# Tile-grained output stores, a two-step finish for the last group across TensorE, VectorE and SyncE, and a smaller weight-load window

A Trainium2 kernel in raw Bass, reviewed for correctness before it was run.

## The reference

~~~python
import numpy as np
import jax
import jax.numpy as jnp
def _softmax(x, axis=-1):
    return jax.nn.softmax(x, axis=axis)
def _gelu(x):
    return jax.nn.gelu(x, approximate=True)
def _silu(x):
    return jax.nn.silu(x)
def _sigmoid(x):
    return jax.nn.sigmoid(x)
def _layernorm(x, axis=-1, eps=1e-05):
    m = jnp.mean(x, axis=axis, keepdims=True)
    v = jnp.var(x, axis=axis, keepdims=True)
    return (x - m) / jnp.sqrt(v + eps)
def _scatter_add(tgt, idx, src, axis=0):
    return tgt.at[idx].add(src)
def _segment_sum(src, seg, n):
    return jax.ops.segment_sum(src, seg, n)
kernel_name = 'mk_cond_resid_d1_seqx_r4_9cdeb0'
def setup_inputs(seed: int=0):
    np.random.seed(seed)
    _w = jnp.asarray
    def _rec_inputs():
        import jax
        import jax.numpy as jnp
        _rk = jax.random.key(seed)
        x = -0.0003929 + 0.9999 * jax.random.normal(jax.random.fold_in(_rk, 1), (64, 64, 256), jnp.float32)
        _lenS = 64 - jax.random.randint(jax.random.fold_in(_rk, 7), (64,), 0, max(1, 64 // 4) + 1, jnp.int32)
        _lenS2 = 64 - jax.random.randint(jax.random.fold_in(_rk, 8), (64,), 0, max(1, 64 // 4) + 1, jnp.int32)
        itok_B_0_63 = jax.random.randint(jax.random.fold_in(_rk, 11), (64,), 0, 64, jnp.int32)
        return (x, itok_B_0_63)
    x, itok_B_0_63 = _rec_inputs()
    def _L0_cond_setup():
        import jax, jax.numpy as jnp
        import numpy as np
        NUM_CATEGORIES = 64
        INPUT_DIM = 256
        HIDDEN_DIM = 256
        B = 64
        S = 64
        key = jax.random.key(seed)
        kx, kc, kw = jax.random.split(key, 3)
        x = jax.random.normal(kx, (B, S, INPUT_DIM), dtype=jnp.float32)
        cat_ids = jax.random.randint(kc, (B,), 0, NUM_CATEGORIES, dtype=jnp.int32)
        W = 0.02 * jax.random.normal(kw, (NUM_CATEGORIES, INPUT_DIM, HIDDEN_DIM), dtype=jnp.float32)
        b = jnp.zeros((NUM_CATEGORIES, HIDDEN_DIM), dtype=jnp.float32)
        return {'x': x, 'cat_ids': cat_ids, 'W': W, 'b': b}
    _L0_cond_all = _L0_cond_setup()
    _L0_cond_in = {k: v for k, v in _L0_cond_all.items() if k in ('W', 'b')}
    del _L0_cond_all
    return {'x': x, 'itok_B_0_63': itok_B_0_63, 'L0_cond_W': _L0_cond_in['W'], 'L0_cond_b': _L0_cond_in['b']}
def reference(x, itok_B_0_63, L0_cond_W, L0_cond_b):
    import jax
    import jax.numpy as jnp
    def _L0_cond_ref(x, cat_ids, W, b):
        import jax, jax.numpy as jnp
        import numpy as np
        NUM_CATEGORIES = 64
        INPUT_DIM = 256
        HIDDEN_DIM = 256
        B = 64
        S = 64
        selected_W = W[cat_ids]
        selected_b = b[cat_ids]
        out = jnp.einsum('bsd,bdh->bsh', x, selected_W) + selected_b[:, None, :]
        return out
    x = x + _L0_cond_ref(x, itok_B_0_63, L0_cond_W, L0_cond_b)
    return x
_drawn_inputs = setup_inputs
def setup_inputs(seed=0):
    import zlib
    import numpy as np
    out = dict(_drawn_inputs(seed))
    spreads = {'L0_cond_b': (0.0, 0.1)}
    factors = {}
    for name, (base, spread) in spreads.items():
        noise = np.random.default_rng([zlib.crc32(name.encode()), seed]).standard_normal(out[name].shape)
        drawn = base * np.exp(spread * noise) if base else spread * noise
        out[name] = jnp.asarray(drawn.astype(out[name].dtype))
    for name, factor in factors.items():
        out[name] = (out[name] * factor).astype(out[name].dtype)
    return out
~~~

## The kernel before

This version passed the check below.

~~~python
import concourse.bass as bass
from concourse import mybir
from contextlib import ExitStack
def conditional_residual(nc, x, cat_ids, w, bias, out):
    f32, bf16, i32 = mybir.dt.float32, mybir.dt.bfloat16, mybir.dt.int32
    ALU = mybir.AluOpType
    ACT = mybir.ActivationFunctionType
    P = 128
    B, S, D = x.shape
    C, _, H = w.shape
    E = D // P
    PAIR = P // S
    TILES = 2
    G = PAIR * TILES
    GROUPS = B // G
    RING = 4
    PASSES = GROUPS // RING
    SLOTS = 2
    IN_FLIGHT = 10
    OUTS = 3 * RING
    EARLY = (GROUPS - OUTS) // (PASSES - 2)
    PARTS = 3
    BAND = 32
    BANDS = B // BAND
    x_dram = x.rearrange("(g t b) s d -> g (b s) t d", t=TILES, b=PAIR)
    out_dram = out.rearrange("(n b) s d -> (b s) n d", b=PAIR)
    w_dram = w.rearrange("c (p e) h -> c p (e h)", e=E)
    with ExitStack() as ctx:
        def sb(name, shape, dt):
            return ctx.enter_context(nc.sbuf_tensor(name, shape, dt))
        def ps(name, shape, dt):
            return ctx.enter_context(nc.psum_tensor(name, shape, dt))
        def sem(name):
            return ctx.enter_context(nc.semaphore(name))
        w_sb = sb("w_sb", [P, C * E * H], f32)
        w_ring = sb("w_ring", [P, RING, G, E, H], f32)
        x_sb = sb("x_sb", [P, RING, TILES, D], f32)
        xt_sb = sb("xt_sb", [P, SLOTS, TILES, E, P], f32)
        out_sb = sb("out_sb", [P, OUTS * TILES * H], f32)
        ids_all = sb("ids_all", [C, B], i32)
        ids_col = sb("ids_col", [B, 1], i32)
        first_row = sb("first_row", [1, B], i32)
        after = sb("after", [B, B], f32)
        earlier = sb("earlier", [B, B], f32)
        repeats = sb("repeats", [B, B], bf16)
        ones_col = sb("ones_col", [B, 1], bf16)
        category = sb("category", [C, 1], f32)
        off_diagonal = sb("off_diagonal", [P, P], f32)
        ident = sb("ident", [P, P], f32)
        table = sb("table", [C, H], f32)
        has_category = sb("has_category", [C, BANDS, PARTS, BAND], f32)
        rest = out_sb[0:PARTS * BAND, 0:BANDS * H].rearrange("p (n h) -> p n h", n=BANDS)
        low = out_sb[0:PARTS * BAND, BANDS * H:2 * BANDS * H].rearrange("p (n h) -> p n h", n=BANDS)
        mid = sb("mid", [PARTS * BAND, BANDS, H], bf16)
        bias_parts = sb("bias_parts", [PARTS * BAND, BANDS, H], bf16)
        off_band = sb("off_band", [PARTS * BAND, BAND], f32)
        own_rows = sb("own_rows", [PARTS * BAND, BAND, S], bf16)
        xt_ps = [ps(f"xt_ps{n}", [P, TILES, E, P], f32) for n in range(SLOTS)]
        out_ps = [ps(f"out_ps{n}", [P, TILES, H], f32) for n in range(RING)]
        count_ps = ps("count_ps", [1, 512], f32)
        gather_ps = ps("gather_ps", [PARTS * BAND, BANDS, H], f32)
        ids_loaded = sem("ids_loaded")
        ids_col_loaded = sem("ids_col_loaded")
        table_loaded = sem("table_loaded")
        after_made = sem("after_made")
        off_diagonal_made = sem("off_diagonal_made")
        off_band_made = sem("off_band_made")
        category_made = sem("category_made")
        earlier_made = sem("earlier_made")
        ident_made = sem("ident_made")
        own_rows_made = sem("own_rows_made")
        repeats_made = sem("repeats_made")
        counted = sem("counted")
        first_made = sem("first_made")
        has_category_made = sem("has_category_made")
        bias_gathered = sem("bias_gathered")
        split_step = sem("split_step")
        bias_split = sem("bias_split")
        x_loaded = [sem(f"x_loaded{k}") for k in range(RING)]
        w_loaded = [sem(f"w_loaded{n}") for n in range(RING * G)]
        w_copied = [sem("w_copied_by_act"), sem("w_copied_by_dve")]
        transposed = sem("transposed")
        xt_ready = sem("xt_ready")
        multiplied = sem("multiplied")
        added = sem("added")
        early_stored = sem("early_stored")
        late_stored = sem("late_stored")
        block = ctx.enter_context(nc.Block())
        def passes(eng, *stages):
            def one(i, is_first, is_last):
                for k in range(RING):
                    for ahead, do in stages:
                        over, at = divmod(k + ahead, RING)
                        if not (is_last and over):
                            do(i + over, at, is_first and not over, is_last)
            for ahead, do in stages:
                for k in range(ahead):
                    do(0, k, True, False)
            one(0, True, False)
            with eng.Fori(1, PASSES - 1) as i:
                one(i, False, False)
            one(PASSES - 1, False, True)
        def values(eng, row, start, n, top):
            return nc.values_load_multi_w_load_instructions(
                row[0:1, bass.ds(start, n)], engines=[eng.engine], min_val=0, max_val=top,
                skip_runtime_bounds_check_because="category numbers are below C by the reference's contract")[1]
        def result(i, k):
            return results(i * RING + k, 1)
        def results(m, n):
            size = n * TILES * H
            return out_sb[:, bass.ds((m % (OUTS // n)) * size, size)].rearrange("p (t h) -> p t h", h=H)
        def store(eng, m, n, done):
            eng.dma_start(out_dram[:, bass.ds(m * (n * TILES), n * TILES), :], results(m, n)).then_inc(done, 16)
        def slot(cat):
            return w_sb[:, bass.ds(cat * (E * H), E * H)]
        def copy_weights(eng, copy, mine, i, k, first):
            if first and k == 0:
                eng.wait_ge(ids_loaded, 16)
            cats = values(eng, ids_all, (i * RING + k) * G, G, C - 1)
            if not first:
                eng.wait_ge(multiplied, (i - 1) * RING + k + 1)
            for n in range(G):
                eng.wait_ge(w_loaded[k * G + n], 16 * (i + 1))
                if n % 2 == mine:
                    copy(w_ring[:, k, n].rearrange("p e h -> p (e h)"), slot(cats[n])).then_inc(w_copied[mine], 1)
        @block.sync
        def _(sp):
            sp.dma_start(ids_all[:, :], cat_ids.rearrange("(o b) -> o b", o=1).to_broadcast([C, B])).then_inc(ids_loaded, 16)
            sp.dma_start(ids_col[:, :], cat_ids.rearrange("(b o) -> b o", o=1)).then_inc(ids_col_loaded, 16)
            for k in range(1, RING):
                sp.dma_start(x_sb[:, k], x_dram[k]).then_inc(x_loaded[k], 16)
            def load_weights(i, n, cat, **cond):
                over, at = divmod(n - IN_FLIGHT, RING * G)
                if over == 0:
                    sp.wait_ge(w_loaded[at], 16 * (i + 1))
                elif not isinstance(i, int):
                    sp.wait_ge(w_loaded[at], 16 * i)
                sp.dma_start(slot(cat), w_dram[bass.ds(cat, 1)].rearrange("c p f -> (c p) f"), **cond).then_inc(w_loaded[n], 16)
            sp.wait_ge(ids_loaded, 16)
            cats = values(sp, ids_all, 0, G, C - 1)
            load_weights(0, 0, cats[0])
            cats += values(sp, ids_all, G, (RING - 1) * G, C - 1)
            sp.wait_ge(first_made, 1)
            firsts = values(sp, first_row, 0, RING * G, 1)
            for n in range(1, RING * G):
                load_weights(0, n, cats[n], cond=firsts[n])
            with sp.Fori(1, PASSES) as i:
                cats = values(sp, ids_all, i * (RING * G), RING * G, C - 1)
                firsts = values(sp, first_row, i * (RING * G), RING * G, 1)
                for n in range(RING * G):
                    load_weights(i, n, cats[n], cond=firsts[n])
            with sp.Fori((GROUPS - OUTS) // 2, GROUPS // 2 - 1) as m:
                sp.wait_ge(added, m * 2 + 2)
                store(sp, m, 2, late_stored)
            for g in range(GROUPS - 2, GROUPS):
                sp.wait_ge(added, g + 1)
                store(sp, g, 1, late_stored)
            sp.wait_ge(late_stored, 16 * (OUTS // 2 + 1))
        @block.scalar
        def _(act):
            act.dma_start(x_sb[:, 0], x_dram[0]).then_inc(x_loaded[0], 16)
            act.dma_start(table[:, :], bias).then_inc(table_loaded, 16)
            def copy(dst, src):
                return nc.scalar.activation(dst, src, ACT.Copy)
            def copy_transposes(i, k, first, last):
                act.wait_ge(transposed, i * RING + k + 1)
                if not (first and k < SLOTS):
                    act.wait_ge(multiplied, i * RING + k - SLOTS + 1)
                copy(xt_sb[:, k % SLOTS], xt_ps[k % SLOTS][:]).then_inc(xt_ready, 1)
            def copy_own(i, k, first, last):
                copy_weights(act, copy, 0, i, k, first)
            def transfers(i, k, first, last):
                g = i * RING + k
                if not (first and k == 0) and not (last and k > 0):
                    act.wait_ge(added, g)
                    at = (k + RING - 1) % RING
                    act.dma_start(x_sb[:, at], x_dram[bass.ds(g + RING - 1, 1)].rearrange("g p t d -> (g p) t d")).then_inc(x_loaded[at], 16)
                if not first and not last and (k + 1) % (RING // EARLY) == 0:
                    store(act, (i - 1) * EARLY + k // (RING // EARLY), 1, early_stored)
            passes(act, (1, copy_transposes), (0, transfers), (2, copy_own))
            act.wait_ge(early_stored, 16 * (GROUPS - OUTS))
        @block.gpsimd
        def _(pool):
            def count(out, columns, step, multiplier):
                return nc.gpsimd.iota(out, pattern=[[step, columns]], base=0, channel_multiplier=multiplier,
                                      allow_small_or_imprecise_dtypes=True)
            count(off_diagonal[:], P, -1, 1).then_inc(off_diagonal_made, 1)
            count(after[:], B, 1, -1).then_inc(after_made, 1)
            count(category[:], 1, 0, 1).then_inc(category_made, 1)
            for part in range(PARTS):
                if part == 0:
                    pool.wait_ge(category_made, 1)
                else:
                    pool.wait_ge(off_band_made, part)
                count(off_band[part * BAND:(part + 1) * BAND, :], BAND, -1, 1).then_inc(off_band_made, 1)
        @block.vector
        def _(dve):
            nc.vector.memset(ones_col[:], 1.0)
            dve.wait_ge(off_diagonal_made, 1)
            nc.vector.tensor_scalar(ident[:], off_diagonal[:], 0.0, None, ALU.is_equal).then_inc(ident_made, 1)
            dve.wait_ge(after_made, 1)
            nc.vector.tensor_scalar(earlier[:], after[:], 0.0, None, ALU.is_gt).then_inc(earlier_made, 1)
            dve.wait_ge(off_band_made, PARTS)
            nc.vector.tensor_scalar(own_rows[:], off_band[:].unsqueeze(2).to_broadcast([PARTS * BAND, BAND, S]),
                                    0.0, None, ALU.is_equal).then_inc(own_rows_made, 1)
            dve.wait_ge(earlier_made, 1)
            dve.wait_ge(ids_loaded, 16)
            dve.wait_ge(ids_col_loaded, 16)
            nc.vector.scalar_tensor_tensor(out=repeats[:], in0=ids_all[0:B, :], scalar=ids_col[:, 0:1], in1=earlier[:],
                                           op0=ALU.is_equal, op1=ALU.mult).then_inc(repeats_made, 1)
            dve.wait_ge(category_made, 1)
            for part in range(PARTS):
                last = nc.vector.tensor_scalar(has_category[:, :, part, :], ids_all[0:C, :].rearrange("c (n b) -> c n b", b=BAND),
                                               category[:, 0:1], None, ALU.is_equal)
            last.then_inc(has_category_made, 1)
            dve.wait_ge(counted, 1)
            nc.vector.tensor_scalar(first_row[:], count_ps[0:1, 0:B], 0.0, None, ALU.is_equal).then_inc(first_made, 1)
            def split_bias():
                dve.wait_ge(bias_gathered, 1)
                nc.vector.tensor_copy(bias_parts[:], gather_ps[:]).then_inc(split_step, 1)
                dve.wait_ge(split_step, 1)
                nc.vector.tensor_tensor(rest, gather_ps[:], bias_parts[:], ALU.subtract).then_inc(split_step, 1)
                dve.wait_ge(split_step, 2)
                nc.vector.tensor_copy(mid[:], rest).then_inc(split_step, 1)
                dve.wait_ge(split_step, 3)
                nc.vector.tensor_tensor(low, rest, mid[:], ALU.subtract).then_inc(split_step, 1)
                nc.vector.tensor_copy(bias_parts[BAND:2 * BAND], mid[BAND:2 * BAND])
                dve.wait_ge(split_step, 4)
                nc.vector.tensor_copy(bias_parts[2 * BAND:3 * BAND], low[2 * BAND:3 * BAND]).then_inc(bias_split, 1)
            def copy_own(i, k, first, last):
                copy_weights(dve, nc.vector.tensor_copy, 1, i, k, first)
                if first and k == 0:
                    split_bias()
            def add_x(i, k, first, last):
                dve.wait_ge(multiplied, i * RING + k + 1)
                if last:
                    dve.wait_ge(early_stored, 16 * (GROUPS - OUTS))
                nc.vector.tensor_tensor(result(i, k), out_ps[k][:], x_sb[:, k], ALU.add).then_inc(added, 1)
            passes(dve, (1, copy_own), (0, add_x))
        @block.tensor
        def _(pe):
            def transpose_x(i, k, first, last):
                g = i * RING + k
                pe.wait_ge(x_loaded[k], 16 * (i + 1))
                if not (first and k < SLOTS):
                    pe.wait_ge(xt_ready, g - SLOTS + 1)
                for t in range(TILES):
                    for e in range(E):
                        last = nc.tensor.transpose(xt_ps[k % SLOTS][:, t, e, :], x_sb[:, k, t, e::E], ident[:])
                last.then_inc(transposed, 1)
            def products(i, k, first, last):
                g = i * RING + k
                if not first:
                    pe.wait_ge(added, (i - 1) * RING + k + 1)
                pe.wait_ge(xt_ready, g + 1)
                for t in range(TILES):
                    for half in range(2):
                        pe.wait_ge(w_copied[half], g * TILES + t + 1)
                    for e in range(E):
                        for b in range(PAIR):
                            nc.tensor.matmul(out_ps[k][b * S:(b + 1) * S, t, :], xt_sb[:, k % SLOTS, t, e, b * S:(b + 1) * S],
                                             w_ring[:, k, t * PAIR + b, e, :],
                                             start=(t == 0 and e == 0), stop=False, skip_group_check=True)
                if first and k == 0:
                    pe.wait_ge(own_rows_made, 1)
                    pe.wait_ge(bias_split, 1)
                for t in range(TILES):
                    tile = g * TILES + t
                    band, at = tile // (BAND // PAIR), tile % (BAND // PAIR)
                    done = nc.tensor.matmul(out_ps[k][:, t, :], own_rows[:, bass.ds(at * PAIR, PAIR), :], bias_parts[:, band, :],
                                            start=False, stop=True, skip_group_check=True)
                done.then_inc(multiplied, 1)
            pe.wait_ge(repeats_made, 1)
            nc.tensor.matmul(count_ps[0:1, 0:B], ones_col[:], repeats[:], start=True, stop=True).then_inc(counted, 1)
            pe.wait_ge(has_category_made, 1)
            pe.wait_ge(table_loaded, 16)
            for n in range(BANDS):
                last = nc.tensor.matmul(gather_ps[:, n, :], has_category[:, n].rearrange("c p b -> c (p b)"), table[:],
                                        start=(n == 0), stop=True, skip_group_check=True)
            last.then_inc(bias_gathered, 1)
            pe.wait_ge(ident_made, 1)
            passes(pe, (1, transpose_x), (0, products))
_INS = ["x", "itok_B_0_63", "L0_cond_W", "L0_cond_b"]
def kernel(**inputs):
    import numpy as np
    import concourse.bacc as bacc
    from concourse import mybir as mb
    from concourse.bass_utils import run_bass_kernel_spmd
    nc = bacc.Bacc("TRN2", target_bir_lowering=False, num_devices=1)
    arrays, args = {}, []
    for name in _INS:
        a = np.ascontiguousarray(inputs[name])
        arrays[f"in_{name}"] = a
        args.append(nc.dram_tensor(f"in_{name}", a.shape, mb.dt.from_np(a.dtype), kind="ExternalInput").ap())
    shape, dtype = inputs["x"].shape, np.dtype("float32")
    out = nc.dram_tensor("out", shape, mb.dt.from_np(dtype), kind="ExternalOutput").ap()
    conditional_residual(nc, *args, out)
    return run_bass_kernel_spmd(nc, [arrays], core_ids=[0]).results[0]["out"]
~~~

## The change

The change shortens the tail of the kernel. In the last group, TensorE finishes tile 0 with its bias and signals, so VectorE can add x and SyncE can store that tile while TensorE multiplies tile 1. To allow this, `results` and `store` now count in tiles instead of groups, and the last group is stored as two single-tile DMAs. The number of weight loads in flight goes from 10 to 9.

~~~diff
--- before.py
+++ after.py
@@ -15,9 +15,9 @@
     GROUPS = B // G
     RING = 4
     PASSES = GROUPS // RING
     SLOTS = 2
-    IN_FLIGHT = 10
+    IN_FLIGHT = 9
     OUTS = 3 * RING
     EARLY = (GROUPS - OUTS) // (PASSES - 2)
     PARTS = 3
     BAND = 32
@@ -104,14 +104,13 @@
             return nc.values_load_multi_w_load_instructions(
                 row[0:1, bass.ds(start, n)], engines=[eng.engine], min_val=0, max_val=top,
                 skip_runtime_bounds_check_because="category numbers are below C by the reference's contract")[1]
         def result(i, k):
-            return results(i * RING + k, 1)
+            return results(i * RING + k, TILES)
         def results(m, n):
-            size = n * TILES * H
-            return out_sb[:, bass.ds((m % (OUTS // n)) * size, size)].rearrange("p (t h) -> p t h", h=H)
+            return out_sb[:, bass.ds((m % (OUTS * TILES // n)) * (n * H), n * H)].rearrange("p (t h) -> p t h", h=H)
         def store(eng, m, n, done):
-            eng.dma_start(out_dram[:, bass.ds(m * (n * TILES), n * TILES), :], results(m, n)).then_inc(done, 16)
+            eng.dma_start(out_dram[:, bass.ds(m * n, n), :], results(m, n)).then_inc(done, 16)
         def slot(cat):
             return w_sb[:, bass.ds(cat * (E * H), E * H)]
         def copy_weights(eng, copy, mine, i, k, first):
             if first and k == 0:
@@ -150,13 +149,15 @@
                 for n in range(RING * G):
                     load_weights(i, n, cats[n], cond=firsts[n])
             with sp.Fori((GROUPS - OUTS) // 2, GROUPS // 2 - 1) as m:
                 sp.wait_ge(added, m * 2 + 2)
-                store(sp, m, 2, late_stored)
-            for g in range(GROUPS - 2, GROUPS):
-                sp.wait_ge(added, g + 1)
-                store(sp, g, 1, late_stored)
-            sp.wait_ge(late_stored, 16 * (OUTS // 2 + 1))
+                store(sp, m, 2 * TILES, late_stored)
+            sp.wait_ge(added, GROUPS - 1)
+            store(sp, GROUPS - 2, TILES, late_stored)
+            for t in range(TILES):
+                sp.wait_ge(added, GROUPS + t)
+                store(sp, (GROUPS - 1) * TILES + t, 1, late_stored)
+            sp.wait_ge(late_stored, 16 * (OUTS // 2 - 1 + 1 + TILES))
         @block.scalar
         def _(act):
             act.dma_start(x_sb[:, 0], x_dram[0]).then_inc(x_loaded[0], 16)
             act.dma_start(table[:, :], bias).then_inc(table_loaded, 16)
@@ -175,9 +176,9 @@
                     act.wait_ge(added, g)
                     at = (k + RING - 1) % RING
                     act.dma_start(x_sb[:, at], x_dram[bass.ds(g + RING - 1, 1)].rearrange("g p t d -> (g p) t d")).then_inc(x_loaded[at], 16)
                 if not first and not last and (k + 1) % (RING // EARLY) == 0:
-                    store(act, (i - 1) * EARLY + k // (RING // EARLY), 1, early_stored)
+                    store(act, (i - 1) * EARLY + k // (RING // EARLY), TILES, early_stored)
             passes(act, (1, copy_transposes), (0, transfers), (2, copy_own))
             act.wait_ge(early_stored, 16 * (GROUPS - OUTS))
         @block.gpsimd
         def _(pool):
@@ -234,9 +235,14 @@
             def add_x(i, k, first, last):
                 dve.wait_ge(multiplied, i * RING + k + 1)
                 if last:
                     dve.wait_ge(early_stored, 16 * (GROUPS - OUTS))
-                nc.vector.tensor_tensor(result(i, k), out_ps[k][:], x_sb[:, k], ALU.add).then_inc(added, 1)
+                if last and k == RING - 1:
+                    for t in range(TILES):
+                        dve.wait_ge(multiplied, GROUPS + t)
+                        nc.vector.tensor_tensor(result(i, k)[:, t], out_ps[k][:, t], x_sb[:, k, t], ALU.add).then_inc(added, 1)
+                else:
+                    nc.vector.tensor_tensor(result(i, k), out_ps[k][:], x_sb[:, k], ALU.add).then_inc(added, 1)
             passes(dve, (1, copy_own), (0, add_x))
         @block.tensor
         def _(pe):
             def transpose_x(i, k, first, last):
@@ -252,24 +258,33 @@
                 g = i * RING + k
                 if not first:
                     pe.wait_ge(added, (i - 1) * RING + k + 1)
                 pe.wait_ge(xt_ready, g + 1)
-                for t in range(TILES):
+                def matrices(t):
                     for half in range(2):
                         pe.wait_ge(w_copied[half], g * TILES + t + 1)
                     for e in range(E):
                         for b in range(PAIR):
                             nc.tensor.matmul(out_ps[k][b * S:(b + 1) * S, t, :], xt_sb[:, k % SLOTS, t, e, b * S:(b + 1) * S],
                                              w_ring[:, k, t * PAIR + b, e, :],
                                              start=(t == 0 and e == 0), stop=False, skip_group_check=True)
+                def own_bias(t):
+                    tile = g * TILES + t
+                    band, at = tile // (BAND // PAIR), tile % (BAND // PAIR)
+                    return nc.tensor.matmul(out_ps[k][:, t, :], own_rows[:, bass.ds(at * PAIR, PAIR), :], bias_parts[:, band, :],
+                                            start=False, stop=True, skip_group_check=True)
+                if last and k == RING - 1:
+                    for t in range(TILES):
+                        matrices(t)
+                        own_bias(t).then_inc(multiplied, 1)
+                    return
+                for t in range(TILES):
+                    matrices(t)
                 if first and k == 0:
                     pe.wait_ge(own_rows_made, 1)
                     pe.wait_ge(bias_split, 1)
                 for t in range(TILES):
-                    tile = g * TILES + t
-                    band, at = tile // (BAND // PAIR), tile % (BAND // PAIR)
-                    done = nc.tensor.matmul(out_ps[k][:, t, :], own_rows[:, bass.ds(at * PAIR, PAIR), :], bias_parts[:, band, :],
-                                            start=False, stop=True, skip_group_check=True)
+                    done = own_bias(t)
                 done.then_inc(multiplied, 1)
             pe.wait_ge(repeats_made, 1)
             nc.tensor.matmul(count_ps[0:1, 0:B], ones_col[:], repeats[:], start=True, stop=True).then_inc(counted, 1)
             pe.wait_ge(has_category_made, 1)
~~~

## The check

The check is the build for the chip, then a run in the instruction-level simulator with its race detector on. The run must end, and the outputs must be finite and agree with the reference within bounds. The ways it can end:

A. it passes
B. a data race: two accesses to the same memory (SBUF, PSUM or DRAM) that nothing orders, a PSUM bank conflict among them
C. a semaphore race: a wait that different increments can meet, or an increment or clear that is not ordered with a wait and can change what the wait sees
D. deadlock or hang: instructions wait on each other for ever, whether the build finds the cycle, the simulator stops, or the run times out
E. NaN or inf turns up in an output or on the way
F. wrong values: finite, but they differ from the reference by more than the check allows
G. a read of memory that was never written or still holds another tile's data, or an access out of bounds
H. the build refuses the kernel: no space, an operand or instruction that the hardware rules do not allow, or a check of the builder such as low-precision accumulation
I. the chip stops the program with an error

## The review, before the run

Constants: E=2, PAIR=2, TILES=2, G=4, GROUPS=16, RING=4, PASSES=4, OUTS=12, EARLY=2.

**PSUM, last group (highest risk).** `out_ps[k]` is `[P, TILES, H]` f32, which is 2·256·4 = 2048 bytes per partition, exactly one bank. The two `xt_ps`, four `out_ps`, `count_ps` and `gather_ps` fill the eight banks. Both tiles of a group therefore share a bank, on all four quadrants.

Before the change, `multiplied` rose once per group, after the final write. VectorE read the bank only then, and TensorE returned to it only after `added`.

In the last group, TensorE now runs `matrices(0)`, `own_bias(0).then_inc(multiplied, 1)` and `matrices(1)`. The only wait before tile 1 is `pe.wait_ge(w_copied[half], g * TILES + t + 1)`, which says nothing about VectorE's read. VectorE passes `dve.wait_ge(multiplied, GROUPS + t)` at 16 and reads `out_ps[3][:, 0]`. TensorE may at that moment be writing `out_ps[3][:, 1]`. The bytes differ, but bank and quadrants are the same. The Trainium skill's PSUM page says such a pair collides even on disjoint columns, so the accesses must be ordered per bank and quadrant.

Timing does not hide it. VectorE's `copy_own` for group 15 raises `w_copied[1]` to 32, which, once ACT's count is also 32, frees `matrices(1)`. VectorE then does `add_x` for group 14, about 0.66 µs at (120+512)/0.96, and starts the tile-0 read. Four fp32 matmuls of 256 columns and the bias matmul probably outlast that. No other semaphore orders the pair.

**Written bits.** `start=(t == 0 and e == 0)` clears the bank once per half of the partitions. Tile 0 accumulates through its bias, and tile 1's first writes meet clear bits and overwrite. The new order is sound; `stop=True` on tile 0 does not touch the bits.

**Counts.**
- `multiplied` reaches 15 before the last group, then 16 and 17. VectorE's waits of 16, 16 and 17 match.
- `added` ends at 17. SyncE waits 15, 16 and 17. TensorE's and ACT's waits on it go no higher than 12, so the extra increment disturbs nothing.
- `late_stored`: m=2..6 gives 5, then 1, then 2, so 8; the wait is 16·(6−1+1+2) = 128. Safe.
- `early_stored`: four stores, 64, unchanged. The last pass waits for it before reusing slots 0..3.

**Output indexing.** In `results(m, n)` a loop store has n=4, modulus 6 and block 1024. For m=2 this is offset 2048, the same as group 4 at 4·512. For m=6 it wraps to 0, matching group 12 mod 12. Tile 31 gives 31 mod 24 = 7, offset 1792, which is group 15's second half (3·512+256). DRAM tiles: early stores 0–7, the loop 8–27, then 28–29, 30 and 31. Each is written once, and the shapes `[128, n, 256]` agree.

**VectorE operands.** `result(i, k)[:, t]`, `out_ps[k][:, t]` and `x_sb[:, k, t]` are all `[128, 256]` f32, with one PSUM input. Safe.

**IN_FLIGHT = 9.** Load j waits for load j−9. For n<9 in the loop, `at = n+7` with target 16·i, the previous pass. Each wait names an earlier load, so there is no cycle, and the previous use of each semaphore, 16 loads back, has finished. This is stricter than 10. Skipped repeats behave as before, since both copying engines wait for every n in order.

**Branch flags.** `products` and `add_x` have ahead=0, so `last and k == RING - 1` selects only group 15 on both engines. `band` is 1 and `at` is 14 and 15, inside `own_rows`.

**Numerics and initialisation.** The same terms are added in the same order within each tile, and no new memory is read.

Least trusted: the unordered TensorE write of tile 1 and VectorE read of tile 0 in one bank. A purely byte-based detector would let it through; one that knows banks would not.

Chances: A 0.29, B 0.64, C 0.01, D 0.01, E 0.005, F 0.015, G 0.01, H 0.015, I 0.005.

Forecast: B.

## The result

The version failed with a data race.

~~~text
PsumBankConflict: PSUM bank conflict (core 0): DVE READ(out_ps3) and the earlier PE WRITE(out_ps3) both use PSUM bank 5, partitions 0-31, and nothing orders them: the earlier instruction is PE instruction #225 and engine DVE is only synchronized with PE instructions through #222. Two engines may not access one 2048-byte PSUM bank within the same 32-partition quadrant at the same time, reads included and whether or not their bytes overlap (here partitions 0-63 on PE and 0-127 on DVE): the bank is one single-ported RAM per partition and the hardware does not arbitrate. On trn2 the NEFF runs to completion and NRT reports TRAINIUM_NC_ERROR_TYPE_PSUM_COLLISION (NRT_EXEC_COMPLETED_WITH_ERR, code 1004), a colliding read can return corrupted data and a colliding Activation or DVE write is mostly dropped; measured for every pairing of a PE write, an Activation read or write and a DVE read or write in one block, clean across quadrants and across banks. Order the two with a semaphore wait, or put them on different banks. (neuron-cc's scheduler fences such pairs, in a pass concourse does not run; Tile serializes the accesses to each PSUM bank.)
Prior Instruction I-2272 :  PE Matmult out=[dt.float32@out_ps3_set+256:[[512, 64], [1, 256]]] in=[dt.float32@w_ring_set+7424:[[8192, 128], [1, 256]], dt.float32@xt_sb_set+896:[[1024, 128], [1, 64]]] start_tensor_calc=False stop_tensor_calc=False tile_size=(128, 64) tile_position=(0, 0) 
Current Instruction I-1794 : DVE TensorTensor wait:S[multiplied]>=16 out=[dt.float32@out_sb_set+1536:[[6144, 128], [1, 256]]] in=[dt.float32@out_ps3_set:[[512, 128], [1, 256]], dt.float32@x_sb_set+1536:[[2048, 128], [1, 256]]] op=AluOpType.add  update:S[added]++1
~~~

## The repair

A later version passed the same check. Against the failing version:

~~~diff
--- before.py
+++ after.py
@@ -58,7 +58,8 @@
         xt_ps = [ps(f"xt_ps{n}", [P, TILES, E, P], f32) for n in range(SLOTS)]
         out_ps = [ps(f"out_ps{n}", [P, TILES, H], f32) for n in range(RING)]
         count_ps = ps("count_ps", [1, 512], f32)
-        gather_ps = ps("gather_ps", [PARTS * BAND, BANDS, H], f32)
+        side_ps = ps("side_ps", [P, TILES, H], f32)
+        gather_ps = side_ps[0:PARTS * BAND]
         ids_loaded = sem("ids_loaded")
         ids_col_loaded = sem("ids_col_loaded")
         table_loaded = sem("table_loaded")
@@ -110,6 +111,8 @@
             return out_sb[:, bass.ds((m % (OUTS * TILES // n)) * (n * H), n * H)].rearrange("p (t h) -> p t h", h=H)
         def store(eng, m, n, done):
             eng.dma_start(out_dram[:, bass.ds(m * n, n), :], results(m, n)).then_inc(done, 16)
+        def last_ps(t):
+            return (out_ps[RING - 1] if t < TILES - 1 else side_ps)[:, t, :]
         def slot(cat):
             return w_sb[:, bass.ds(cat * (E * H), E * H)]
         def copy_weights(eng, copy, mine, i, k, first):
@@ -218,9 +221,9 @@
             nc.vector.tensor_scalar(first_row[:], count_ps[0:1, 0:B], 0.0, None, ALU.is_equal).then_inc(first_made, 1)
             def split_bias():
                 dve.wait_ge(bias_gathered, 1)
-                nc.vector.tensor_copy(bias_parts[:], gather_ps[:]).then_inc(split_step, 1)
+                nc.vector.tensor_copy(bias_parts[:], gather_ps).then_inc(split_step, 1)
                 dve.wait_ge(split_step, 1)
-                nc.vector.tensor_tensor(rest, gather_ps[:], bias_parts[:], ALU.subtract).then_inc(split_step, 1)
+                nc.vector.tensor_tensor(rest, gather_ps, bias_parts[:], ALU.subtract).then_inc(split_step, 1)
                 dve.wait_ge(split_step, 2)
                 nc.vector.tensor_copy(mid[:], rest).then_inc(split_step, 1)
                 dve.wait_ge(split_step, 3)
@@ -239,7 +242,7 @@
                 if last and k == RING - 1:
                     for t in range(TILES):
                         dve.wait_ge(multiplied, GROUPS + t)
-                        nc.vector.tensor_tensor(result(i, k)[:, t], out_ps[k][:, t], x_sb[:, k, t], ALU.add).then_inc(added, 1)
+                        nc.vector.tensor_tensor(result(i, k)[:, t], last_ps(t), x_sb[:, k, t], ALU.add).then_inc(added, 1)
                 else:
                     nc.vector.tensor_tensor(result(i, k), out_ps[k][:], x_sb[:, k], ALU.add).then_inc(added, 1)
             passes(dve, (1, copy_own), (0, add_x))
@@ -259,31 +262,31 @@
                 if not first:
                     pe.wait_ge(added, (i - 1) * RING + k + 1)
                 pe.wait_ge(xt_ready, g + 1)
-                def matrices(t):
+                def matrices(t, tile_ps, new_bank):
                     for half in range(2):
                         pe.wait_ge(w_copied[half], g * TILES + t + 1)
                     for e in range(E):
                         for b in range(PAIR):
-                            nc.tensor.matmul(out_ps[k][b * S:(b + 1) * S, t, :], xt_sb[:, k % SLOTS, t, e, b * S:(b + 1) * S],
+                            nc.tensor.matmul(tile_ps[b * S:(b + 1) * S], xt_sb[:, k % SLOTS, t, e, b * S:(b + 1) * S],
                                              w_ring[:, k, t * PAIR + b, e, :],
-                                             start=(t == 0 and e == 0), stop=False, skip_group_check=True)
-                def own_bias(t):
+                                             start=(new_bank and e == 0), stop=False, skip_group_check=True)
+                def own_bias(t, tile_ps):
                     tile = g * TILES + t
                     band, at = tile // (BAND // PAIR), tile % (BAND // PAIR)
-                    return nc.tensor.matmul(out_ps[k][:, t, :], own_rows[:, bass.ds(at * PAIR, PAIR), :], bias_parts[:, band, :],
+                    return nc.tensor.matmul(tile_ps, own_rows[:, bass.ds(at * PAIR, PAIR), :], bias_parts[:, band, :],
                                             start=False, stop=True, skip_group_check=True)
                 if last and k == RING - 1:
                     for t in range(TILES):
-                        matrices(t)
-                        own_bias(t).then_inc(multiplied, 1)
+                        matrices(t, last_ps(t), True)
+                        own_bias(t, last_ps(t)).then_inc(multiplied, 1)
                     return
                 for t in range(TILES):
-                    matrices(t)
+                    matrices(t, out_ps[k][:, t, :], t == 0)
                 if first and k == 0:
                     pe.wait_ge(own_rows_made, 1)
                     pe.wait_ge(bias_split, 1)
                 for t in range(TILES):
-                    done = own_bias(t)
+                    done = own_bias(t, out_ps[k][:, t, :])
                 done.then_inc(multiplied, 1)
             pe.wait_ge(repeats_made, 1)
             nc.tensor.matmul(count_ps[0:1, 0:B], ones_col[:], repeats[:], start=True, stop=True).then_inc(counted, 1)
~~~

## Which parts matter

Each of these was run through the same check:

- only the part of the repair at lines 61 to 61 (from `gather_ps = ps("gather_ps", [PARTS * BAND, BANDS, H], f32)`) of the failing version: failed with a data race, as before
- the repair without its part at lines 221 to 242 (from `nc.vector.tensor_copy(bias_parts[:], gather_ps[:]).then_inc(split_step`) of the failing version: gave wrong values ("output 0 (64, 64, 256): relative error 7.925e-02 (under 2e-2 is asked for); farthest at (62, 29, 198): 0.8063350915908813 for -1.2530367374420166")

## Why

The fault is the early signal inside the last group. `out_ps[k]` is `[P, TILES, H]` in f32, so 2·256·4 = 2048 bytes per partition: both tiles of a group share one bank. The failing version runs this for group 15:

`matrices(t)`
`own_bias(t).then_inc(multiplied, 1)`

With t=0 the second line raises `multiplied` from 15 to 16. TensorE then goes on to tile 1 in the same bank, waiting only on `w_copied`. VectorE passes `dve.wait_ge(multiplied, GROUPS + t)` at 16 and reads `out_ps[k][:, t]` for t=0. Nothing ties that read to the tile-1 matmuls.

The message fits this. The VectorE instruction carries `wait:S[multiplied]>=16`, reads `out_ps3_set` at offset 0 and writes `out_sb_set+1536`; tile 30 gives (30 mod 24)·256 = 1536. The TensorE instruction writes `out_ps3_set+256`, which is tile 1. Its `w_ring_set+7424` is 3·2048 + 2·512 + 256, so k=3, matrix 2, e=1. That is t=1, b=0, e=1, the third matmul of tile 1. In the simulator it came before VectorE's read of tile 0. The columns differ, but partitions 0-31 of bank 5 are common to both, and VectorE is synchronized only through PE #222 while the write is #225.

Before the change `multiplied` rose once per group, after the last write to the bank, so a byte-disjoint early read never arose.

The repair gives the last tile another bank. `last_ps(t)` returns `out_ps[RING - 1]` for tile 0 and `side_ps` for tile 1, and `matrices(t, last_ps(t), True)` and `own_bias(t, last_ps(t))` write there. After `multiplied` reaches 16, TensorE no longer touches `out_ps[3]`; VectorE reads tile 1 from `side_ps` only at 17. This is a cure: the overlap of multiply and add stays, and the shared bank is gone.

`side_ps` is the old `gather_ps` bank widened to 128 partitions, so no ninth bank is needed. Its reuse is ordered: VectorE's reads in `split_bias` precede `bias_split`, which TensorE waits for in group 0.

The part runs decide three points.

- Line 61 alone, the allocation, failed with the race as before. The new buffer cures nothing by itself.
- Without lines 221 to 242, VectorE still reads `out_ps[k][:, t]` for tile 1, and the run reaches the output comparison with wrong values and no race reported. So moving TensorE's tile-1 writes removes the race, and the changed read at line 242 supplies the right data.
- The same run shows that `gather_ps[:]` in `split_bias` still builds, so those two edits are not needed for the build.

The wrong values fit stale data: group 11's tile 1 is still in that half of `out_ps[3]`. The farthest element is in batch 62, and group 15's tile 1 holds batches 62 and 63. Two batches of 64 with unrelated products and bias would give about 0.45·√(2/64) ≈ 0.080, close to the reported 0.07925, if the error is a ratio of norms.

For tile 1 the `True` for `new_bank` looks necessary, because the gather matmuls left written bits set in that bank; leaving it out was not run. For ordinary groups `t == 0` equals the old rule. `IN_FLIGHT = 9`, the tile-counted `results` and `store`, and the `late_stored` count are untouched in the passing version and have nothing to do with the fault.

Not settled: why the tool names #225 and not an earlier matmul of tile 1, and how long the two accesses overlap in time.

## On a chip

Yes, if the two accesses meet in time, which nothing in the code prevents. The tool message and the Trainium skill's page "PSUM — Partial Sum Buffer" both say that the bank is not arbitrated: the run ends with status 1004, and colliding reads can return wrong data, here in tile 0 of the last group. Nothing shown is a run of this kernel on a chip.

## The review in hindsight

The forecast was B and the review named the exact pair. The deciding step was to size the bank, "exactly one bank. The two `xt_ps`, four `out_ps`, `count_ps` and `gather_ps` fill the eight banks", and then to ask what TensorE waits for before tile 1: `pe.wait_ge(w_copied[half], g * TILES + t + 1)`, "which says nothing about VectorE's read". Its values of 15, 16 and 17 for `multiplied` agree with the `wait:S[multiplied]>=16` in the message.

One weak point is the paragraph "Timing does not hide it". It says "probably outlast that" without working out how long the fp32 matmuls take. The missing wait already settled the matter, and the durations add nothing to it.

The review left 0.29 on A, and the doubt it names last is that a "purely byte-based detector would let it through". That is a doubt about the tool, not about the code. The store indices, `late_stored` and `IN_FLIGHT`, which it found sound, stayed as they were in the passing version.

## What to carry to other kernels

When a change signals part of a PSUM tensor as finished so that another engine can start early, check whether the producer's remaining writes fall in the same 2 KiB bank and in any of the same 32-partition quadrants. Disjoint columns do not make it safe; look for a wait that orders the two accesses, or for different banks.
When work moves to another bank, move the writer and the reader together. Here moving only the writer removed the race and left the reader with old, finite values.
